# A change to a kernel

A Trainium2 kernel in raw Bass. Each change is traced through the code before it is run; then its result is given, and at the end why.

## The inputs

From the reference program:

~~~python
kernel_name = 'mk_conv_seq_d2_conv_nhwc128_r4_c4fa64'
~~~

The reference program's inputs, by name, type and shape:

~~~text
x: float32 [1, 64, 64, 32]
L0_conv_tm_ln_in_w: float32 [2, 32]
L0_conv_tm_ln_in_b: float32 [2, 32]
L0_conv_tm_ap_w: float32 [2, 32, 32]
L0_conv_tm_ap_b: float32 [2, 32]
L0_conv_tm_ag_w: float32 [2, 32, 32]
L0_conv_tm_ag_b: float32 [2, 32]
L0_conv_tm_bp_w: float32 [2, 32, 32]
L0_conv_tm_bp_b: float32 [2, 32]
L0_conv_tm_bg_w: float32 [2, 32, 32]
L0_conv_tm_bg_b: float32 [2, 32]
L0_conv_tm_g_w: float32 [2, 32, 32]
L0_conv_tm_g_b: float32 [2, 32]
L0_conv_tm_lnout_w: float32 [2, 32]
L0_conv_tm_lnout_b: float32 [2, 32]
L0_conv_tm_zo_w: float32 [2, 32, 32]
L0_conv_tm_zo_b: float32 [2, 32]
L0_conv_ta_ln_w: float32 [2, 32]
L0_conv_ta_ln_b: float32 [2, 32]
L0_conv_ta_q_w: float32 [2, 32, 128]
L0_conv_ta_k_w: float32 [2, 32, 128]
L0_conv_ta_v_w: float32 [2, 32, 128]
L0_conv_ta_b_w: float32 [2, 32, 4]
L0_conv_ta_g_w: float32 [2, 32, 128]
L0_conv_ta_g_b: float32 [2, 128]
L0_conv_ta_o_w: float32 [2, 128, 32]
L0_conv_ta_o_b: float32 [2, 32]
L0_conv_pt_ln_w: float32 [32]
L0_conv_pt_ln_b: float32 [32]
L0_conv_pt_1_w: float32 [32, 128]
L0_conv_pt_1_b: float32 [128]
L0_conv_pt_2_w: float32 [128, 32]
L0_conv_pt_2_b: float32 [32]
L1_conv_w1: float32 [32, 8]
L1_conv_b1: float32 [8]
L1_conv_gamma: float32 [8]
L1_conv_beta: float32 [8]
L1_conv_mean: float32 [8]
L1_conv_var: float32 [8]
L1_conv_w2: float32 [8, 200]
L1_conv_b2: float32 [200]
~~~

## The kernel

This version passes the check below. Parts that the changes do not touch are left out, as marked.

~~~python
from contextlib import ExitStack
import concourse.bass as bass
from concourse import mybir
ALU = mybir.AluOpType
ACT = mybir.ActivationFunctionType
F32 = mybir.dt.float32
F32R = mybir.dt.float32r
AX_X = mybir.AxisListType.X
N = 64
C = 32
GB = 128 // C
RB = N // GB
F = RB * N
HALF = F // 2
HB = RB // 2
H = 4
# ... lines 17 to 21 left out
PW = N + 2 * PAD
# ... lines 23 to 29 left out
for _n in ("pt_w", "pt_b", "pt_b2", "fold_tm0", "fold_tm1", "fold_pt", "bn_b1", "bn_gamma", "bn_beta", "bn_mean", "bn_var",
           "tm0_gb", "tm1_gb", "ta0_gb", "ta1_gb",
           "eps5", "eps5x16", "eps3", "mask_g0", "mask_g1", "lo_z", "lo_w", "lo_q", "lo_pair", "lo_row"):
# ... lines 33 to 35 left out
TAW = 2 * 128 + GB * H + C
CONST = ("center", "mean", "ident", "bdscale", "pair")
def build_program(nc, z_rows, z_cols, vecs, consts, selrow, tm_w, tm_rows, ta_w, ta_qk, pt_w, inv_w1, inv_w2, out):
    with ExitStack() as ctx:
        def sb(name, cols, dt=F32, parts=128):
# ... lines 41 to 47 stand in the diff
        def shared(name):
            for norm in NORMS:
                if name == norm + "_xn":
                    return "ln_xn", 2 * [n for n in NORMS if n not in LN_BIAS_FOLDED].index(norm)
                if name.startswith(norm + "_"):
                    return "ln_" + name[len(norm) + 1:], 2 * NORMS.index(norm)
            for kind in ("tm", "ta"):
                if name[:2] == kind and name[2] in "01" and name[3] == "_":
                    return kind + name[3:], int(name[2]) * RAISES.get(name[4:], 2)
            return name, 0
        def sig(name):
            name = shared(name)[0]
            if name not in signals:
                signals[name] = ctx.enter_context(nc.semaphore(name))
            return signals[name]
        def at(name, count):
            return shared(name)[1] + count
        psum = ctx.enter_context(nc.psum_tensor("psum", [128, 8 * HALF], F32))
        bank = [psum[:, i * HALF:(i + 1) * HALF] for i in range(8)]
        z0R = sb("z0R", F)
        z0T = sb("z0T", F)
# ... lines 69 to 72 left out
        taw = sb("taw", 2 * TAW)
        ptw = sb("ptw", 4 * 128 + C)
        ivw1 = sb("ivw1", 128)
        def V(name):
            return vec[:, VEC[name]:VEC[name] + 1]
# ... lines 78 to 83 left out
        pairr = sb("pairr", 128, F32R)
        wyh = sb("wyh", 2 * H * 128)
        wohalf = sb("wohalf", 2 * C)
        identr = sb("identr", 128, F32R)
# ... lines 88 to 91 left out
        ab = sb("ab", RB * 128)
        vals = sb("vals", 8 * HALF)
        gth = sb("gth", GB * F)
        og = sb("og", GB * F)
        braw = sb("braw", H * N)
        bhi = sb("bhi", H * N, F32R)
        bst = sb("bst", 2 * H * N, F32R)
        mx = sb("mx", 16 * 8, F32R)
        rsum = sb("rsum", 16 * 8)
        rinv = sb("rinv", 16 * 8)
        NE = 4
        soft = sb("soft", 8 * HALF)
        E_ = [soft[:, i * HALF:(i + 1) * HALF] for i in range(NE)]
        PN = [soft[:, i * HALF:(i + 1) * HALF] for i in (4, 5)]
        PT = [soft[:, i * HALF:(i + 1) * HALF] for i in (6, 7)]
        lnroom = sb("lnroom", 4 * F)
        sq, logv, rstd, xn = [[room[:, i * F:(i + 1) * F] for room in (lnroom, Y)] for i in range(4)]
        x = sb("x", F)
        y = sb("y", F)
        gate = sb("gate", F)
        gateR = sb("gateR", F)
        th = sb("th", F)
        xg = gateR
        abth = soft[:, 4 * HALF:5 * HALF]
# ... lines 116 to 122 stand in the diff
        z2R = sb("z2R", F)
        z2T, z4T, z3T = z0R, z0T, z1R
        perm = [vals[:, 0:F], vals[:, F:2 * F], gate]
        arrive = [vals[:, 2 * F:3 * F], vals[:, 3 * F:4 * F], z1T]
        qk = soft[0:32, 0:2 * 2 * H * 128]
        rowraw = gate[0:4, 0:4 * C]
# ... lines 129 to 131 left out
        hid = [og[:, i * HALF:(i + 1) * HALF] for i in range(8)]
        xpad = soft[:, 0:PH * PW]
        zr = x
        zhi = gateR[:, :].bitcast(F32R)
        zst = sb("zst", F, F32R)
        NPROD, NSUM = 8, 4
        prod = [gth[:, i * F:(i + 1) * F] for i in range(4)] + [vals[:, i * F:(i + 1) * F] for i in range(4)]
# ... lines 139 to 145 stand in the diff
            return ap.rearrange("p (n r g) -> p n g r", n=HB, g=GB)
        def sorted_cols(ap):
            return ap.rearrange("p (n g r) -> p n g r", n=HB, g=GB)
        xpad_v = xpad[:, :].rearrange("p (a b) -> p a b", b=PW)
        def window(ch, dr, dn):
            r0 = PAD + HB * ch + dr
            return xpad_v[:, r0:r0 + HB, PAD + dn:PAD + dn + N]
        def rows8(ap):
            return ap.rearrange("p (a b) -> p a b", b=N)
        AB_BANKS = ((4, 5, 6, 7), (0, 1, 2, 3))
        T_ORDER = (0, 2, 1, 3)
        def unit_parts(b):
            return bank[b].rearrange("p (r a k) -> p r a k", a=2, k=C)
        TILES = 16
        LAG_T, LAG_A, LAG_G, LAG_OUT = 3, 4, 5, 6
# ... lines 161 to 175 stand in the diff
            return buf.rearrange("p (n r) -> p n r", r=RB)[:, :, 4 * m:4 * m + 4]
        TAP_ORDER = sorted(range(TAPS), key=lambda p: (p % KS != PAD, p))
        HEAD_SINGLES, PAIRS = 1, 12
        SUMS = [(i,) for i in range(HEAD_SINGLES)]
# ... lines 180 to 183 left out
        def kern_banks(i):
            return psum[:, (2 + 2 * (i % 3)) * HALF:(4 + 2 * (i % 3)) * HALF]
# ... lines 186 to 201 left out
        def _(sp):
            for ch in range(2):
                sp.dma_start(half(z0R, ch), z_rows[:, ch * HALF:(ch + 1) * HALF]).then_inc(sig(f"in_z0R_{ch}"), 16)
            sp.dma_start(tmw[:, 0:768], tm_w[:, 0:768]).then_inc(sig("in_tmw"), 16)
            sp.dma_start(z0T[:, :], z_cols).then_inc(sig("in_z0T"), 16)
            sp.wait_ge(sig("in_tmw"), at("in_tmw", 16))
            sp.dma_start(cst[:, 256:], consts[:, 256:]).then_inc(sig("in_const"), 16)
            sp.dma_start(tmw[:, 768:], tm_w[:, 768:]).then_inc(sig("in_tmw1"), 16)
            sp.dma_start(ptw[:, :], pt_w).then_inc(sig("in_ptw"), 16)
            sp.wait_ge(sig("tm0_ab"), at("tm0_ab", 8))
            sp.dma_start(taw[:, :], ta_w).then_inc(sig("in_taw"), 16)
            sp.dma_start(ivw1[:, :], inv_w1).then_inc(sig("in_ivw1"), 16)
            sp.dma_start(qk[:, :], ta_qk).then_inc(sig("in_qk"), 16)
            sp.dma_start(ivw2raw, inv_w2).then_inc(sig("in_ivw2"), 16)
            def relayout(i, name):
                sp.wait_ge(sig(f"{name}_permuted"), at(f"{name}_permuted", 1))
                sp.dma_start(hop[i][:, :], perm[i][:, :]).then_inc(sig(f"{name}_hop"), 16)
                sp.wait_ge(sig(f"{name}_hop"), at(f"{name}_hop", 16))
                for g in range(GB):
                    sp.dma_start(arrive[i][g * C:(g + 1) * C, :].rearrange("c (s f) -> c s f", s=GB),
                                 hop[i][:, g * RB * RB:(g + 1) * RB * RB].rearrange("(s c) f -> c s f", s=GB),
                                 ).then_inc(sig(f"{name}_arrived"), 16)
# ... lines 224 to 238 stand in the diff
            for ch in range(2):
                sp.wait_ge(sig("inv_result"), at("inv_result", ch + 1))
                sp.dma_start(out[:, ch * HALF:(ch + 1) * HALF], half(res, ch)).then_inc(sig("stored"), 16)
            sp.wait_ge(sig("stored"), at("stored", 32))
        @block.gpsimd
        def _(pool):
            pool.memset(selraw[:, :], 0.0).then_inc(sig("sel_zero"), 1)
            pool.wait_ge(sig("sel_zero"), at("sel_zero", 1))
            for ch in range(2):
                pool.dma_start(selraw[2 * ch:2 * ch + 2, N * ch:N * ch + N], selrow[:, 0:N]).then_inc(sig("in_rows"), 16)
# ... lines 249 to 255 left out
            def settle(i, name, dst, is_gate=False):
# ... lines 257 to 259 left out
                if is_gate:
                    op = pool.tensor_scalar(dst, src, 0.5, 0.5, ALU.mult, ALU.add)
# ... lines 262 to 268 left out
            def attention(st):
                def opened(ch):
                    for g in range(GB):
                        pool.wait_ge(sig(f"{st}_g_act"), at(f"{st}_g_act", GB * ch + g + 1))
                        part = gth[:, g * F + ch * HALF:g * F + (ch + 1) * HALF]
                        pool.tensor_scalar(part, part, 1.0, 1.0, ALU.mult, ALU.add).then_inc(sig(f"{st}_opened"), 1)
                opened(0)
                for t in range(1, TILES + LAG_G):
                    if t <= TILES:
                        u = t - 1
                        pool.wait_ge(sig(f"{st}_rinv"), at(f"{st}_rinv", u + 1))
                        if u >= 2:
                            pool.wait_ge(sig(f"{st}_ptrans"), at(f"{st}_ptrans", u - 1))
                        pool.tensor_tensor(
                            PN[u % 2][:, :].rearrange("p (a k) -> p a k", k=N),
# ... lines 284 to 290 stand in the diff
                        m, g = tile_of(u)
                        pos = slice(g * F + 4 * m * N, g * F + 4 * (m + 1) * N)
                        if u < TILES - 1:
                            pool.wait_ge(sig(f"{st}_opened"), at(f"{st}_opened", GB * (m // 2) + g + 1))
                            pool.wait_ge(sig(f"{st}_avout"), at(f"{st}_avout", u + 1))
                            pool.tensor_tensor(og[:, pos], gth[:, pos], avout[u % 2], ALU.mult).then_inc(sig(f"{st}_og"), 1)
            permute(2, "z2", z2R, "tm1_z")
            settle(2, "z2", z2T)
            attention("ta0")
            attention("ta1")
            pool.wait_ge(sig("ta1_probs"), at("ta1_probs", TILES))
            pool.memset(xpad[:, :], 0.0).then_inc(sig("xpad_zero"), 1)
            for i in range(PAIRS):
# ... lines 304 to 307 left out
                pool.tensor_tensor(psums[i % NSUM], prod[SUMS[j][0] % NPROD], prod[SUMS[j][1] % NPROD], ALU.add).then_inc(sig("inv_sum"), 1)
        @block.scalar
        def _(act):
            def squares(name):
                src, dst, sset, cb, vb, w, eps = LN[name]
                for ch in range(2):
                    act.wait_ge(sig(f"{name}_centered"), at(f"{name}_centered", ch + 1))
                    nc.scalar.activation(half(sq[sset], ch), bank[cb[ch]][:, :], ACT.Square).then_inc(sig(f"{name}_sq"), 1)
            def log_variance(name, ch):
                src, dst, sset, cb, vb, w, eps = LN[name]
                act.wait_ge(sig(f"{name}_var"), at(f"{name}_var", ch + 1))
                nc.scalar.activation(half(logv[sset], ch), bank[vb[ch]][:, :], ACT.Ln, bias=V(eps)).then_inc(sig(f"{name}_logv"), 1)
            def inverse_deviation(name, ch):
                sset = LN[name][2]
                act.wait_ge(sig(f"{name}_logv"), at(f"{name}_logv", ch + 1))
                nc.scalar.activation(half(rstd[sset], ch), half(logv[sset], ch), ACT.Exp, scale=-0.5).then_inc(sig(f"{name}_rstd"), 1)
# ... lines 324 to 340 left out
            nc.scalar.activation(bnscale[:, 0:1], V("bn_var"), ACT.Ln, bias=V("eps3")).then_inc(sig("bn_log"), 1)
# ... lines 342 to 359 left out
            def t_out(st):
                for b in (0, 1):
# ... lines 362 to 365 left out
                    nc.scalar.activation(tP[:, :].rearrange("m (n g c) -> m c g n", g=GB, c=C)[:, 8 * b:8 * b + 8],
                                         bank[b][0:64, :].rearrange("m (c g n) -> m c g n", c=8, g=GB),
                                         ACT.Copy).then_inc(sig(f"{st}_tP_act"), 1)
            def t_back(st):
                act.wait_ge(sig(f"{st}_ttr"), at(f"{st}_ttr", 1))
                nc.scalar.activation(sorted_cols(half(tB, 0)), raw_cols(bank[6][:, :]), ACT.Copy).then_inc(sig(f"{st}_tB_act"), 1)
# ... lines 372 to 385 left out
            nc.scalar.preload_act_table_set("natural_log_exp_and_others")
            t_out("tm1")
            t_back("tm1")
# ... lines 389 to 404 stand in the diff
                                             ACT.Copy).then_inc(sig(f"{st}_v_act"), 1)
                def gate(ch, g):
                    act.wait_ge(sig(f"{st}_gates"), at(f"{st}_gates", GB * ch + g + 1))
                    nc.scalar.activation(gth[:, g * F + ch * HALF:g * F + (ch + 1) * HALF], bank[GBANKS[ch][g]], ACT.Tanh,
                                         bias=halfgb[:, 2 + s:3 + s], scale=0.5).then_inc(sig(f"{st}_g_act"), 1)
                def exponentials(t):
                    act.wait_ge(sig(f"{st}_lowered"), at(f"{st}_lowered", t + 1))
                    if t >= NE:
                        act.wait_ge(sig(f"{st}_probs"), at(f"{st}_probs", t - NE + 1))
                    nc.scalar.activation(E_[t % NE], bank[t % 4], ACT.Exp).then_inc(sig(f"{st}_exp"), 1)
                def transposed_out(u):
# ... lines 416 to 418 left out
                    nc.scalar.activation(PT[u % 2], bank[T_BANK], ACT.Copy).then_inc(sig(f"{st}_PT"), 1)
                def values_out(u):
                    act.wait_ge(sig(f"{st}_av"), at(f"{st}_av", u + 1))
                    if u >= 2:
# ... lines 423 to 437 stand in the diff
            attention("ta1", 1)
            layer_norm("pt_ln", False)
            act.wait_ge(sig("folded"), 1)
# ... lines 441 to 444 left out
            for ch in range(2):
                act.wait_ge(sig("inv_zproj"), at("inv_zproj", ch + 1))
                nc.scalar.activation(half(zr, ch), bank[2 + ch][:, :], ACT.Relu, bias=bnscale[:, 3:4],
                                     scale=bnscale[:, 2:3]).then_inc(sig("inv_zr"), 1)
            for ch in range(2):
                act.wait_ge(sig("inv_acc"), len(SUMS))
                nc.scalar.activation(half(res, ch), bank[ch][:, :], ACT.Copy).then_inc(sig("inv_result"), 1)
        @block.vector
        def _(dve):
            def layer_norm(name):
                src, dst, sset, cb, vb, w, eps = LN[name]
                if name in LN_BIAS_FOLDED:
                    for ch in range(2):
                        dve.wait_ge(sig(f"{name}_rstd"), at(f"{name}_rstd", ch + 1))
                        nc.vector.scalar_tensor_tensor(half(dst, ch), bank[cb[ch]], V(w + "_w"), half(rstd[sset], ch),
                                                       ALU.mult, ALU.mult).then_inc(sig(f"{name}_x"), 1)
                    return
                for ch in range(2):
                    dve.wait_ge(sig(f"{name}_rstd"), at(f"{name}_rstd", ch + 1))
                    nc.vector.tensor_tensor(half(xn[sset], ch), bank[cb[ch]][:, :], half(rstd[sset], ch),
                                            ALU.mult).then_inc(sig(f"{name}_xn"), 1)
                    dve.wait_ge(sig(f"{name}_xn"), at(f"{name}_xn", ch + 1))
                    nc.vector.tensor_scalar(half(dst, ch), half(xn[sset], ch), V(w + "_w"), V(w + "_b"),
                                            ALU.mult, ALU.add).then_inc(sig(f"{name}_x"), 1)
            nc.vector.memset(sq[0][:, 0:256], 0.0).then_inc(sig("blank"), 1)
            dve.wait_ge(sig("in_vec"), at("in_vec", 16))
            nc.vector.tensor_scalar(halfgb[:, :], vec[:, VEC["tm0_gb"]:VEC["tm0_gb"] + 4], 0.5, None, ALU.mult).then_inc(sig("halfgb"), 1)
# ... lines 472 to 475 left out
            nc.vector.scalar_tensor_tensor(rows[:, :], rowhi.bitcast(F32), V("lo_row")[0:4, :], rowraw[:, :],
                                           ALU.mult, ALU.add).then_inc(sig("rows_ready"), 1)
            layer_norm("tm0_ln")
            def score_weights():
                for s in range(2):
                    dve.wait_ge(sig("qk_product"), at("qk_product", s + 1))
                    nc.vector.tensor_tensor(wyh[:, s * 512:(s + 1) * 512].rearrange("p (h m) -> p h m", h=H),
                                            bank[6 + s][:, :].rearrange("p (h m) -> p h m", h=H),
                                            K("bdscale").unsqueeze(1).broadcast_to([128, H, 128]), ALU.mult).then_inc(sig("wyh_ready"), 1)
            def attention_constants():
                dve.wait_ge(sig("in_const"), at("in_const", 16))
                nc.vector.tensor_copy(pairr[:, :], K("pair")).then_inc(sig("pair_ready"), 1)
                nc.vector.tensor_copy(identr[:, :], K("ident")).then_inc(sig("pair_ready"), 1)
# ... lines 489 to 492 left out
            def other_weights():
                dve.wait_ge(sig("w2_hi"), at("w2_hi", 1))
                nc.vector.scalar_tensor_tensor(w2s[:, :], w2hi.bitcast(F32), V("lo_w"), ivw2raw,
                                               ALU.mult, ALU.add).then_inc(sig("w2_ready"), 1)
            def attention_weights():
# ... lines 498 to 503 left out
                nc.vector.tensor_tensor(bnscale[:, 0:1], V("bn_b1"), V("bn_mean"), ALU.subtract).then_inc(sig("bn_b"), 1)
                dve.wait_ge(sig("bn_b"), at("bn_b", 2))
                nc.vector.scalar_tensor_tensor(bnscale[:, 3:4], bnscale[:, 0:1], bnscale[:, 2:3], V("bn_beta"),
                                               ALU.mult, ALU.add).then_inc(sig("bn_ready"), 1)
            def ab_product(st):
                for hb in range(2):
                    for g in range(GB):
                        u = GB * hb + g
                        dve.wait_ge(sig(f"{st}_abtanh"), at(f"{st}_abtanh", u + 1))
                        nc.vector.scalar_tensor_tensor(
                            ab[:, :].rearrange("p (r g k) -> p r g k", g=GB, k=C)[:, HB * hb:HB * hb + HB, g, :],
                            abth[:, (u % 2) * 256:(u % 2) * 256 + 256].rearrange("p (r k) -> p r k", k=C), 1.0,
                            unit_parts(AB_BANKS[hb][g])[:, :, 0, :], ALU.add, ALU.mult).then_inc(sig(f"{st}_ab"), 1)
            def tm_rest(st, s, g, zres, znew, others, weights):
# ... lines 518 to 521 left out
                if st == "tm0":
                    dve.wait_ge(sig("bias_products"), 1)
                    nc.vector.tensor_tensor(folded[:, :], bank[7][:, 0:3], vec[:, VEC["fold_tm0"]:VEC["fold_tm0"] + 3],
                                            ALU.add).then_inc(sig("folded"), 1)
                dve.wait_ge(sig(f"{st}_ttr"), at(f"{st}_ttr", 2))
                nc.vector.tensor_copy(sorted_cols(half(tB, 1)), raw_cols(bank[7][:, :])).then_inc(sig(f"{st}_tB_dve"), 1)
# ... lines 528 to 531 left out
                if st == "tm0":
                    for ch in range(2):
                        dve.wait_ge(sig("tm0_gtanh"), at("tm0_gtanh", ch + 1))
                        nc.vector.tensor_scalar(half(gate, ch), half(th, ch), 0.5, 0.5, ALU.mult, ALU.add).then_inc(sig("tm0_gate"), 1)
# ... lines 536 to 541 left out
                for ch in range(2):
                    dve.wait_ge(sig(f"{st}_zo"), at(f"{st}_zo", ch + 1))
                    nc.vector.scalar_tensor_tensor(half(upd, ch), bank[6 + ch][:, :], folded[:, s:s + 1], half(g, ch),
                                                   ALU.add, ALU.mult).then_inc(sig(f"{st}_upd"), 1)
                for ch in range(2):
                    dve.wait_ge(sig(f"{st}_upd"), at(f"{st}_upd", ch + 1))
                    nc.vector.tensor_tensor(half(znew, ch), half(upd, ch), half(zres, ch), ALU.add).then_inc(sig(f"{st}_z"), 1)
            ab_product("tm0")
            tm_rest("tm0", 0, gate, z0T, z1T, (), involution_weights)
# ... lines 551 to 553 left out
            def attention(st, s, zres, znew, others, part_of):
# ... lines 555 to 557 left out
                def residual(m):
                    for name in others if m == 0 else ():
                        dve.wait_ge(sig(name), at(name, 1))
                    dve.wait_ge(sig(f"{st}_oproj"), at(f"{st}_oproj", m + 1))
                    src = bank[OUT_BANK][:, 0:256]
                    if part_of is cols_of:
# ... lines 564 to 581 stand in the diff
                                              bank[VBANKS[ch][g]]).then_inc(sig(f"{st}_v_dve"), 1)
                def maximum(t):
# ... lines 584 to 600 stand in the diff
                        pos = slice(g * F + 4 * m * N, g * F + 4 * (m + 1) * N)
                        dve.wait_ge(sig(f"{st}_opened"), at(f"{st}_opened", 8))
                        dve.wait_ge(sig(f"{st}_av"), at(f"{st}_av", TILES))
                        nc.vector.tensor_tensor(
                            og[:, pos].rearrange("p (i a q) -> p a i q", i=2, a=2),
                            gth[:, pos].rearrange("p (i a q) -> p a i q", i=2, a=2), av_pairs(), ALU.mult).then_inc(sig(f"{st}_og"), 1)
                    if t >= LAG_OUT and (t - LAG_OUT) % GB == GB - 1:
                        residual((t - LAG_OUT) // GB)
            attention_weights()
            attention("ta0", 0, z2T, z3T, ("z2_settled",), cols_of)
            attention("ta1", 1, z3T, z4T, (), rows_of)
            layer_norm("pt_ln")
            def relu(n):
                dve.wait_ge(sig("pt_hproj"), at("pt_hproj", n + 1))
                nc.vector.tensor_scalar(hid[n], bank[4 + n % 4], folded[:, 2:3], 0.0, ALU.add, ALU.max).then_inc(sig("pt_hdve"), 1)
            def padded_result(ch):
                dve.wait_ge(sig("xpad_zero"), at("xpad_zero", 1))
                dve.wait_ge(sig("pt_hused"), at("pt_hused", ch + 1))
                nc.vector.scalar_tensor_tensor(window(ch, 0, 0), rows8(bank[ch][:, :]), V("pt_b2"), rows8(half(z4T, ch)),
                                               ALU.add, ALU.add).then_inc(sig("pt_z"), 1)
# ... lines 621 to 626 left out
            for ch in range(2):
                dve.wait_ge(sig("inv_zr"), at("inv_zr", ch + 1))
                nc.vector.tensor_copy(half(zhi, ch), half(zr, ch)).then_inc(sig("inv_zhi"), 1)
                dve.wait_ge(sig("inv_zhi"), at("inv_zhi", ch + 1))
                nc.vector.scalar_tensor_tensor(half(zst, ch), half(zhi, ch).bitcast(F32), V("lo_z"), half(zr, ch),
                                               ALU.mult, ALU.add).then_inc(sig("inv_zst"), 1)
            for i, p in enumerate(TAP_ORDER):
# ... lines 634 to 644 left out
                nc.vector.scalar_tensor_tensor(rows8(prod[i % NPROD]), rows8(kern_banks(i)),
                                               vec[:, VEC["b2"] + p:VEC["b2"] + p + 1],
                                               xpad_v[:, p % KS:p % KS + RB, p // KS:p // KS + N],
                                               ALU.add, ALU.mult).then_inc(sig("inv_prod"), 1)
        @block.tensor
        def _(pe):
            mm = nc.tensor.matmul
# ... lines 652 to 654 left out
            def centre(name, waits):
                src, dst, sset, cb, vb, w, eps = LN[name]
                for ch in range(2):
                    for who, count in waits[ch]:
                        pe.wait_ge(sig(who), at(who, count))
                    mm(bank[cb[ch]], K("center"), half(src, ch), start=name not in LN_OF_SUM, stop=True,
                       skip_group_check=True).then_inc(sig(f"{name}_centered"), 1)
# ... lines 662 to 679 left out
            def query_key_products():
                pe.wait_ge(sig("in_qk"), at("in_qk", 16))
                for s in range(2):
                    for h in range(H):
                        q0 = s * 1024 + h * 128
                        last = mm(bank[6 + s][:, h * 128:(h + 1) * 128], qk[:, q0:q0 + 128], qk[:, q0 + 512:q0 + 640], start=True, stop=True)
# ... lines 686 to 695 left out
            def ab_projections(st, s, hb):
# ... lines 697 to 699 left out
                for r in range(HB):
                    for ch in range(2):
                        for g in range(GB):
                            r0 = (HB * hb + r) * N
                            w0 = s * 768 + g * 128
                            w = tmw[C * g:C * g + C, w0:w0 + 128].rearrange("p (a h k) -> p a h k", h=2, k=C)[:, :, ch, :]
                            last = mm(bank[AB_BANKS[hb][g]][N * ch:N * ch + N, 2 * C * r:2 * C * r + 2 * C].rearrange("p (a k) -> p a k", k=C),
# ... lines 707 to 713 left out
            def triangle(st, lhs_kind, between):
                pe.wait_ge(sig(f"{st}_ab"), at(f"{st}_ab", 8))
                for c in [hf * CH + cc for cc in range(CH) for hf in range(2)]:
# ... lines 717 to 721 left out
                    last = mm(bank[c // 8][0:64, (c % 8) * N:(c % 8 + 1) * N].rearrange("p (g r) -> p g r", g=GB),
                              kept[:, :, lhs_kind * CH + cc], moved[:, :, :, (1 - lhs_kind) * CH + cc], start=True, stop=True)
                    if c % 8 == 7:
                        last.then_inc(sig(f"{st}_t"), 1)
            def triangle_back(st, s, in_gap):
                if st == "tm0":
# ... lines 728 to 731 left out
                    for tm in range(2):
                        mm(bank[7][:, tm:tm + 1], tmw[:, tm * 768 + 640:tm * 768 + 768], V(f"tm{tm}_lnout_b"), start=True, stop=True,
                           skip_group_check=True)
                    mm(bank[7][:, 2:3], ptw[0:C, 0:128], V("pt_b")[0:C, :], start=True, stop=True,
                       skip_group_check=True).then_inc(sig("bias_products"), 1)
# ... lines 737 to 741 left out
                for n in range(RB):
                    if n == HB:
                        pe.wait_ge(sig("folded"), 1)
                    last = nc.tensor.transpose(bank[6 + n // HB][:, (n % HB) * N:(n % HB + 1) * N],
                                               tP[:, n * 128:(n + 1) * 128], K("ident")[0:64, 0:64])
                    if n % HB == HB - 1:
                        last.then_inc(sig(f"{st}_ttr"), 1)
                layer_norm(f"{st}_lno", ([(f"{st}_tB_act", 1)], [(f"{st}_tB_dve", 1)]), 1)
                in_gap()
                for ch in range(2):
                    pe.wait_ge(sig(f"{st}_lno_x"), at(f"{st}_lno_x", ch + 1))
                    mm(bank[6 + ch][:, :], tmw[:, s * 768 + 640:s * 768 + 768], half(y, ch), start=True, stop=True).then_inc(sig(f"{st}_zo"), 1)
# ... lines 754 to 778 left out
            triangle_back("tm1", 1, in_gap)
            def attention(st, s, swap, ln_waits):
                w0 = s * TAW
                layer_norm(f"{st}_ln", ln_waits, 0 if s == 0 else None)
# ... lines 783 to 801 stand in the diff
                            last = mm(bank[VBANKS[ch][g]][:, 128 * j:128 * j + 128], x[C * g:C * g + C, r * N:(r + 2) * N], taw[C * g:C * g + C, w0:w0 + 128],
                                      start=True, stop=True, skip_group_check=True)
                            if j == 3:
                                last.then_inc(sig(f"{st}_vproj"), 1)
                def gates(ch):
                    for g in range(GB):
                        mm(bank[GBANKS[ch][g]], taw[C * g:C * g + C, w0 + 128:w0 + 256], x[C * g:C * g + C, ch * HALF:(ch + 1) * HALF],
# ... lines 809 to 815 stand in the diff
                                m, g = tile_of(t)
                                r = 4 * m + 2 * i2 + a
                                last = mm(bank[t % 4][64 * i2:64 * i2 + 64, :].rearrange("p (h a k) -> p h a k", h=H, a=2)[:, :, a, :],
                                          x[C * g:C * g + C, r * N:(r + 1) * N],
                                          Y[C * g:C * g + C, :].rearrange("p (h f) -> p h f", h=H)[:, :, r * N:(r + 1) * N],
# ... lines 821 to 841 stand in the diff
                    pe.wait_ge(sig(f"{st}_og"), at(f"{st}_og", 4 * m + 4))
                    if m == 0:
                        pe.wait_ge(sig(f"{st}_g_act"), at(f"{st}_g_act", 6))
                    else:
                        pe.wait_ge(sig(f"{st}_znew"), at(f"{st}_znew", m))
                    for b in range(GB):
                        if swap:
                            q = og[:, :].rearrange("p (g r q) -> p q g r", g=GB, r=RB)[:, b * RB:(b + 1) * RB, :, 4 * m:4 * m + 4]
                        else:
                            q = rows_of(og[:, b * F:(b + 1) * F], m)
# ... lines 852 to 859 stand in the diff
                        else:
                            pe.wait_ge(sig(f"{st}_PT"), at(f"{st}_PT", u))
                        pe.wait_ge(sig(f"{st}_probs"), at(f"{st}_probs", u + 1))
                        for h in range(H):
# ... lines 864 to 874 stand in the diff
                        pe.wait_ge(sig(f"{st}_PT"), at(f"{st}_PT", u + 1))
                        if u == 0:
                            pe.wait_ge(sig(f"{st}_g_act"), at(f"{st}_g_act", 8))
                        else:
                            pe.wait_ge(sig(f"{st}_avout"), at(f"{st}_avout", u))
                        for i2 in range(2):
                            v0 = value_block(m, g, i2)
                            for a in range(2):
                                for h in range(H):
                                    last = mm(bank[AV_BANK + a][C * h:C * h + C, 64 * i2:64 * i2 + 64],
                                              vals[64 * a:64 * a + 64, v0 + C * h:v0 + C * h + C],
# ... lines 886 to 892 stand in the diff
                        out_projection((t - LAG_OUT) // GB)
            attention("ta0", 0, True, ([("tm1_upd", 1)], [("tm1_upd", 2)]))
            attention("ta1", 1, False, ([("ta0_znew", 4)], []))
            layer_norm("pt_ln", ([("ta1_znew", 2)], [("ta1_znew", 4)]))
            pe.wait_ge(sig("in_ptw"), at("in_ptw", 16))
            def hidden(ns):
                for n in ns:
# ... lines 900 to 902 left out
                    mm(bank[4 + n % 4], ptw[:, (n % 4) * 128:(n % 4 + 1) * 128], half(x, n // 4), start=True, stop=True,
                       ).then_inc(sig("pt_hproj"), 1)
            def second_layer(ch):
                pe.wait_ge(sig("pt_hact"), 2 * ch + 2)
                pe.wait_ge(sig("pt_hdve"), 2 * ch + 2)
                for g in range(GB):
                    last = mm(bank[ch][C * g:C * g + C, :], ptw[:, 512:512 + C], hid[4 * ch + g], start=True, stop=True,
                              skip_group_check=True)
                last.then_inc(sig("pt_hused"), 1)
# ... lines 912 to 915 left out
            for ch in range(2):
# ... lines 917 to 919 left out
                mm(rows8(bank[2 + ch][:, :]), ivw1[:, :], window(ch, 0, 0), start=True, stop=True).then_inc(sig("inv_zproj"), 1)
# ... lines 921 to 923 left out
            LAG = 2
            kern = 0
            for j in range(len(SUMS) + LAG):
                while kern < TAPS and (j >= len(SUMS) or kern <= SUMS[j][-1]):
# ... lines 928 to 930 left out
                    for ch in range(2):
                        pe.wait_ge(sig("inv_zst"), ch + 1)
                        last = mm(half(kern_banks(kern), ch), w2s[:, p * 128:(p + 1) * 128], half(zst, ch), start=True, stop=True)
                    last.then_inc(sig("inv_kern"), 1)
# ... lines 935 to 944 left out
                for ch in range(2):
                    last = mm(bank[ch], K("ident"), half(term, ch), start=(j == LAG), stop=(j == len(SUMS) + LAG - 1))
                last.then_inc(sig("inv_acc"), 1)
# ... lines 948 to 1028 left out
        args.append(nc.dram_tensor(name, v.shape, F32, kind="ExternalInput").ap())
# ... lines 1030 to 1033 left out
~~~

## The check

Each version is built for the chip and then run in the instruction-level simulator with its race detector on. The run must end, and the outputs must be finite and agree with the reference within bounds. A version can fail by a data race, a semaphore race, a deadlock, NaN or inf, wrong values, a read of memory that it has not written, or a refusal by the build. The simulator fills memory that was never written with NaN and refuses most reads of bytes that still belong to an earlier tile. The race detector takes semaphore waits and drains, with what follows from them, as order. Queue order serves between TensorE's matmuls and transposes, except in the row-tile case below; on another engine it does not order a compute instruction's write after an earlier compute instruction's read, whatever the distance. It also counts as data races, when nothing orders them, two engines on one PSUM bank and 32-partition quadrant, reads included; two matmuls from different row tiles of one tiling mode into one bank and quadrant; and two Pool instructions in which different Q7 cores both read or both write the same 16 partitions, the cores being counted from each operand's start partition. A wait on an engine's compute instruction covers its earlier compute instructions. Most reads of SBUF or PSUM bytes last written under another tensor's name are refused, padding included.

## Change 1, to the kernel above

~~~diff
--- before.py
+++ after.py
@@ -41,7 +41,7 @@
             return ctx.enter_context(nc.sbuf_tensor(name, [parts, cols], dt))
         signals = {}
         NORMS = ("tm0_ln", "tm0_lng", "tm0_lno", "tm1_ln", "tm1_lno", "ta0_ln", "ta1_ln", "pt_ln")
-        RAISES = {"abproj": 8, "abtanh": 8, "ab": 8, "t": 4, "tB_act": 1, "tB_dve": 1, "bhi": 1, "braw": 32, "bias_hop": 16,
+        RAISES = {"abproj": 8, "abtanh": 8, "ab": 8, "t": 4, "tB_act": 1, "tB_dve": 1, "bhi": 1,
                   "yproj": 8, "y_act": 4, "y_dve": 4, "vproj": 8, "v_act": 4, "v_dve": 4, "gates": 8, "g_act": 8, "opened": 8, "znew": 4, "oproj": 4}
         RAISES.update({k: 16 for k in ("scores", "max", "lowered", "exp", "sum", "rinv", "probs", "ptrans", "PT", "av", "og")})
         RAISES["avout"] = 15
@@ -116,7 +116,6 @@
         tP = og[0:64, 0:2 * F]
         tB = og[:, 2 * F:3 * F]
         upd = og[:, 3 * F:4 * F]
-        brow = y[0:16, :]
         avout = [y[:, i * 256:(i + 1) * 256] for i in range(2)]
         z1T = sb("z1T", F)
         z1R = sb("z1R", F)
@@ -139,7 +138,6 @@
         psums = [lnroom[:, i * F:(i + 1) * F] for i in range(NSUM)]
         res = Y[:, 0:F]
         hop = [nc.dram_tensor(f"hop{i}", (128, F), F32, kind="Internal").ap() for i in range(3)]
-        bias_hop = [nc.dram_tensor(f"bias_hop{i}", (GB * H, F), F32, kind="Internal").ap() for i in range(2)]
         def half(buf, ch):
             return buf[:, ch * HALF:(ch + 1) * HALF]
         def raw_cols(ap):
@@ -161,15 +159,21 @@
         QUADS = 4
         def tile_of(t):
             return t // GB, t % GB
-        YBANKS = ((2, 3, 6, 7), (0, 1, 4, 5))
-        VBANKS = ((2, 3, 6, 7), (0, 1, 4, 5))
-        GBANKS = ((2, 3, 6, 7), (4, 5, 6, 7))
+        YBANKS = ((0, 1, 6, 7), (4, 5, 6, 7))
+        VBANKS = ((2, 3, 4, 5), (4, 5, 6, 7))
+        GBANKS = ((4, 5, 6, 7), (4, 5, 6, 7))
+        BIAS_BANK = 2
         T_BANK, OUT_BANK, AV_BANK = 4, 5, 6
         def value_block(m, g, i2):
             return ((m // 2) * GB + g) * HALF + ((m % 2) * 2 + i2) * 128
         def av_pairs():
             return psum[:, AV_BANK * HALF:(AV_BANK + 2) * HALF].rearrange("p (a f) -> p a f", a=2)[:, :, 0:128].rearrange(
                 "p a (i q) -> p a i q", i=2)
+        def bias_part(par):
+            return psum[64 * par:64 * par + 64, BIAS_BANK * HALF:(BIAS_BANK + GB) * HALF].rearrange("k (g f) -> k g f", g=GB)[
+                :, :, 0:HB * H].rearrange("k g (j h) -> k g j h", h=H)
+        def bias_rows(dup, par):
+            return braw[64 * dup:64 * dup + 64, :].rearrange("k (h g j a) -> k a g j h", h=H, g=GB, a=2)[:, par]
         def rows_of(buf, m):
             return buf[:, 4 * m * N:4 * (m + 1) * N]
         def cols_of(buf, m):
@@ -224,15 +228,6 @@
             relayout(0, "z1")
             relayout(1, "gate1")
             relayout(2, "z2")
-            def attention(st, s):
-                sp.wait_ge(sig(f"{st}_brow"), at(f"{st}_brow", 2))
-                sp.dma_start(bias_hop[s][:, :], brow).then_inc(sig(f"{st}_bias_hop"), 16)
-                sp.wait_ge(sig(f"{st}_bias_hop"), at(f"{st}_bias_hop", 16))
-                for part in range(2):
-                    sp.dma_start(braw[part * N:(part + 1) * N, :].rearrange("q (h k) -> q h k", h=H),
-                                 bias_hop[s].rearrange("(h g) (r k) -> (g r) h k", h=H, k=N)).then_inc(sig(f"{st}_braw"), 16)
-            attention("ta0", 0)
-            attention("ta1", 1)
             sp.wait_ge(sig("pt_z"), at("pt_z", 2))
             sp.dma_start(xpad_v[C:128, 0:PAD, :], xpad_v[0:128 - C, RB:RB + PAD, :]).then_inc(sig("halo"), 16)
             sp.dma_start(xpad_v[0:128 - C, PAD + RB:PH, :], xpad_v[C:128, PAD:2 * PAD, :]).then_inc(sig("halo"), 16)
@@ -284,7 +279,7 @@
                             E_[u % NE][:, :].rearrange("p (a k) -> p a k", k=N),
                             rinv[:, 8 * u:8 * u + 8].unsqueeze(2).broadcast_to([128, 8, N]), ALU.mult,
                         ).then_inc(sig(f"{st}_probs"), 1)
-                    if t == 4:
+                    if t == 3:
                         opened(1)
                     if t >= LAG_G:
                         u = t - LAG_G
@@ -389,16 +384,15 @@
             layer_norm("tm1_lno", False, loaded=True)
             def attention(st, s):
                 layer_norm(f"{st}_ln", loaded=s == 0)
-                for ch in range(2):
-                    act.wait_ge(sig(f"{st}_bproj"), at(f"{st}_bproj", ch + 1))
-                    nc.scalar.activation(brow[:, ch * HALF:(ch + 1) * HALF], bank[4 + ch][0:16, :],
-                                         ACT.Copy).then_inc(sig(f"{st}_brow"), 1)
-                for ch in range(2):
+                act.wait_ge(sig(f"{st}_bproj"), at(f"{st}_bproj", 2))
+                for dup in range(2):
+                    nc.scalar.activation(bias_rows(dup, 0), bias_part(0), ACT.Copy).then_inc(sig(f"{st}_b_act"), 1)
+                def factors_out(ch):
                     for h in (0, 2):
                         act.wait_ge(sig(f"{st}_yproj"), at(f"{st}_yproj", 4 * ch + h + 1))
                         nc.scalar.activation(half(Y[:, h * F:(h + 1) * F], ch), bank[YBANKS[ch][h]],
                                              ACT.Copy).then_inc(sig(f"{st}_y_act"), 1)
-                for ch in range(2):
+                def values_from(ch):
                     for g in (0, 2):
                         act.wait_ge(sig(f"{st}_vproj"), at(f"{st}_vproj", 4 * ch + g + 1))
                         nc.scalar.activation(vals[:, (4 * ch + g) * HALF:(4 * ch + g + 1) * HALF], bank[VBANKS[ch][g]],
@@ -423,15 +417,23 @@
                         act.wait_ge(sig(f"{st}_og"), at(f"{st}_og", u - 1))
                     nc.scalar.activation(
                         avout[u % 2][:, :].rearrange("p (i a q) -> p a i q", i=2, a=2), av_pairs(), ACT.Copy).then_inc(sig(f"{st}_avout"), 1)
+                factors_out(0)
+                values_from(0)
                 for g in range(GB):
                     gate(0, g)
-                for t in range(TILES + LAG_A):
-                    if LAG_T <= t < TILES + LAG_T:
+                exponentials(0)
+                exponentials(1)
+                factors_out(1)
+                exponentials(2)
+                exponentials(3)
+                values_from(1)
+                for g in range(GB):
+                    gate(1, g)
+                for t in range(LAG_T, TILES + LAG_A):
+                    if t < TILES + LAG_T:
                         transposed_out(t - LAG_T)
-                    if t < TILES:
+                    if GB <= t < TILES:
                         exponentials(t)
-                    if t < GB:
-                        gate(1, t)
                     if LAG_A <= t < TILES + LAG_A - 1:
                         values_out(t - LAG_A)
             attention("ta0", 0)
@@ -564,18 +566,22 @@
                         src = src.rearrange("p (n r) -> p n r", r=4)
                     nc.vector.scalar_tensor_tensor(part_of(znew, m), src, V(f"{st}_ob"), part_of(zres, m),
                                                    ALU.add, ALU.add).then_inc(sig(f"{st}_znew"), 1)
-                for ch in range(2):
+                dve.wait_ge(sig(f"{st}_bproj"), at(f"{st}_bproj", 2))
+                for dup in range(2):
+                    nc.vector.tensor_copy(bias_rows(dup, 1), bias_part(1)).then_inc(sig(f"{st}_b_dve"), 1)
+                dve.wait_ge(sig(f"{st}_b_act"), at(f"{st}_b_act", 2))
+                dve.wait_ge(sig(f"{st}_b_dve"), at(f"{st}_b_dve", 2))
+                nc.vector.tensor_copy(bhi[:, :], braw[:, :]).then_inc(sig(f"{st}_bhi"), 1)
+                dve.wait_ge(sig(f"{st}_bhi"), at(f"{st}_bhi", 1))
+                for again in range(2):
+                    nc.vector.scalar_tensor_tensor(bst[:, :].rearrange("p (h a q) -> p h a q", h=H, a=2)[:, :, again, :],
+                                                   bhi[:, :].bitcast(F32).rearrange("p (h q) -> p h q", h=H), V("lo_pair"),
+                                                   braw[:, :].rearrange("p (h q) -> p h q", h=H), ALU.mult, ALU.add).then_inc(sig(f"{st}_bst"), 1)
+                def factors_out(ch):
                     for h in (1, 3):
                         dve.wait_ge(sig(f"{st}_yproj"), at(f"{st}_yproj", 4 * ch + h + 1))
                         nc.vector.tensor_copy(half(Y[:, h * F:(h + 1) * F], ch), bank[YBANKS[ch][h]]).then_inc(sig(f"{st}_y_dve"), 1)
-                dve.wait_ge(sig(f"{st}_braw"), at(f"{st}_braw", 32))
-                nc.vector.tensor_copy(bhi[:, :], braw[:, :]).then_inc(sig(f"{st}_bhi"), 1)
-                dve.wait_ge(sig(f"{st}_bhi"), at(f"{st}_bhi", 1))
-                for again in range(2):
-                    nc.vector.scalar_tensor_tensor(bst[:, :].rearrange("p (h a k) -> p h a k", h=H, a=2)[:, :, again, :],
-                                                   bhi[:, :].bitcast(F32).rearrange("p (h k) -> p h k", h=H), V("lo_pair"),
-                                                   braw[:, :].rearrange("p (h k) -> p h k", h=H), ALU.mult, ALU.add).then_inc(sig(f"{st}_bst"), 1)
-                for ch in range(2):
+                def values_from(ch):
                     for g in (1, 3):
                         dve.wait_ge(sig(f"{st}_vproj"), at(f"{st}_vproj", 4 * ch + g + 1))
                         nc.vector.tensor_copy(vals[:, (4 * ch + g) * HALF:(4 * ch + g + 1) * HALF],
@@ -584,17 +590,28 @@
                     dve.wait_ge(sig(f"{st}_scores"), at(f"{st}_scores", t + 1))
                     nc.vector.tensor_reduce(mx[:, 8 * t:8 * t + 8], bank[t % 4].rearrange("p (a k) -> p a k", k=N), AX_X, ALU.max,
                                             negate=True).then_inc(sig(f"{st}_max"), 1)
-                maximum(0)
-                for t in range(TILES + LAG_OUT):
-                    if t + 1 < TILES:
+                def total(u):
+                    dve.wait_ge(sig(f"{st}_exp"), at(f"{st}_exp", u + 1))
+                    nc.vector.tensor_reduce(rsum[:, 8 * u:8 * u + 8], E_[u % NE].rearrange("p (a k) -> p a k", k=N),
+                                            AX_X, ALU.add).then_inc(sig(f"{st}_sum"), 1)
+                    dve.wait_ge(sig(f"{st}_sum"), at(f"{st}_sum", u + 1))
+                    nc.vector.reciprocal(rinv[:, 8 * u:8 * u + 8], rsum[:, 8 * u:8 * u + 8]).then_inc(sig(f"{st}_rinv"), 1)
+                factors_out(0)
+                values_from(0)
+                for t in range(4):
+                    maximum(t)
+                total(0)
+                factors_out(1)
+                total(1)
+                maximum(4)
+                maximum(5)
+                total(2)
+                values_from(1)
+                for t in range(LAG_T, TILES + LAG_OUT):
+                    if 6 <= t + 1 < TILES:
                         maximum(t + 1)
-                    if 1 <= t <= TILES:
-                        u = t - 1
-                        dve.wait_ge(sig(f"{st}_exp"), at(f"{st}_exp", u + 1))
-                        nc.vector.tensor_reduce(rsum[:, 8 * u:8 * u + 8], E_[u % NE].rearrange("p (a k) -> p a k", k=N),
-                                                AX_X, ALU.add).then_inc(sig(f"{st}_sum"), 1)
-                        dve.wait_ge(sig(f"{st}_sum"), at(f"{st}_sum", u + 1))
-                        nc.vector.reciprocal(rinv[:, 8 * u:8 * u + 8], rsum[:, 8 * u:8 * u + 8]).then_inc(sig(f"{st}_rinv"), 1)
+                    if 4 <= t <= TILES:
+                        total(t - 1)
                     if t == TILES + LAG_A - 1:
                         u = TILES - 1
                         m, g = tile_of(u)
@@ -783,19 +800,20 @@
                 if s == 0:
                     query_key_products()
                 pe.wait_ge(sig("in_taw"), at("in_taw", 16))
+                pe.wait_ge(sig(f"{st}_ln_logv"), at(f"{st}_ln_logv", 2))
                 for ch in range(2):
                     pe.wait_ge(sig(f"{st}_ln_x"), at(f"{st}_ln_x", ch + 1))
-                    mm(bank[4 + ch][0:16, :], taw[:, w0 + 256:w0 + 272], half(x, ch), start=True, stop=True).then_inc(sig(f"{st}_bproj"), 1)
-                for ch in range(2):
+                    for j in range(4 * ch, 4 * ch + 4):
+                        for g in range(GB):
+                            last = mm(bank[BIAS_BANK + g][:, H * j:H * j + H], x[C * g:C * g + C, 2 * j * N:(2 * j + 2) * N],
+                                      taw[C * g:C * g + C, w0 + 256 + g:w0 + 272 + g - GB + 1:GB], start=True, stop=True, skip_group_check=True)
+                    last.then_inc(sig(f"{st}_bproj"), 1)
+                def factors(ch):
                     for h in range(H):
-                        if ch == 1 and YBANKS[ch][h] >= 4:
-                            pe.wait_ge(sig(f"{st}_brow"), at(f"{st}_brow", YBANKS[ch][h] - 3))
-                        pe.wait_ge(sig("wyh_ready"), at("wyh_ready", 2 if s == 1 or h == 3 else 1))
+                        pe.wait_ge(sig("wyh_ready"), at("wyh_ready", 2))
                         mm(bank[YBANKS[ch][h]], wyh[:, s * 512 + h * 128:s * 512 + (h + 1) * 128], half(x, ch),
                            start=True, stop=True).then_inc(sig(f"{st}_yproj"), 1)
                 def values(ch):
-                    pe.wait_ge(sig(f"{st}_y_act"), at(f"{st}_y_act", 2 * ch + 2))
-                    pe.wait_ge(sig(f"{st}_y_dve"), at(f"{st}_y_dve", 2 * ch + 2))
                     for j in range(4):
                         for g in range(GB):
                             r = 8 * ch + 2 * j
@@ -809,7 +827,9 @@
                            start=True, stop=True, skip_group_check=True).then_inc(sig(f"{st}_gates"), 1)
                 def scores(p):
                     for t in (2 * p, 2 * p + 1):
-                        mm(bank[t % 4], pairr[:, :], bst[:, :], start=True, stop=False, skip_group_check=True)
+                        for h in range(H):
+                            mm(bank[t % 4][:, 128 * h:128 * h + 128], bst[:, 128 * h:128 * h + 128], pairr[:, :], start=h == 0, stop=False,
+                               skip_group_check=True)
                     for a in range(2):
                         for i2 in range(2):
                             for t in (2 * p, 2 * p + 1):
@@ -821,21 +841,39 @@
                                           start=False, stop=False, skip_group_check=True)
                                 if a == 1 and i2 == 1:
                                     last.then_inc(sig(f"{st}_scores"), 1)
+                def lower(t):
+                    pe.wait_ge(sig(f"{st}_max"), at(f"{st}_max", t + 1))
+                    mm(bank[t % 4].rearrange("p (a k) -> p a k", k=N), identr[:, :],
+                       mx[:, 8 * t:8 * t + 8].unsqueeze(2).broadcast_to([128, 8, N]),
+                       start=False, stop=True, skip_group_check=True).then_inc(sig(f"{st}_lowered"), 1)
+                factors(0)
+                pe.wait_ge(sig(f"{st}_b_act"), at(f"{st}_b_act", 2))
+                pe.wait_ge(sig(f"{st}_b_dve"), at(f"{st}_b_dve", 2))
                 values(0)
-                values(1)
+                pe.wait_ge(sig(f"{st}_bst"), at(f"{st}_bst", 2))
+                pe.wait_ge(sig("pair_ready"), at("pair_ready", 2))
+                pe.wait_ge(sig(f"{st}_y_act"), at(f"{st}_y_act", 2))
+                pe.wait_ge(sig(f"{st}_y_dve"), at(f"{st}_y_dve", 2))
+                scores(0)
                 pe.wait_ge(sig(f"{st}_v_act"), at(f"{st}_v_act", 2))
                 pe.wait_ge(sig(f"{st}_v_dve"), at(f"{st}_v_dve", 2))
                 gates(0)
-                pe.wait_ge(sig(f"{st}_bst"), at(f"{st}_bst", 2))
-                pe.wait_ge(sig("pair_ready"), at("pair_ready", 2))
-                pe.wait_ge(sig(f"{st}_v_act"), at(f"{st}_v_act", 3))
-                pe.wait_ge(sig(f"{st}_v_dve"), at(f"{st}_v_dve", 3))
-                scores(0)
-                pe.wait_ge(sig(f"{st}_g_act"), at(f"{st}_g_act", 2))
                 scores(1)
+                lower(0)
+                lower(1)
+                pe.wait_ge(sig(f"{st}_g_act"), at(f"{st}_g_act", 4))
+                factors(1)
+                lower(2)
+                lower(3)
+                pe.wait_ge(sig(f"{st}_exp"), at(f"{st}_exp", 2))
+                scores(2)
+                pe.wait_ge(sig(f"{st}_y_act"), at(f"{st}_y_act", 4))
+                pe.wait_ge(sig(f"{st}_y_dve"), at(f"{st}_y_dve", 4))
+                values(1)
+                pe.wait_ge(sig(f"{st}_exp"), at(f"{st}_exp", 4))
+                scores(3)
                 pe.wait_ge(sig(f"{st}_v_act"), at(f"{st}_v_act", 4))
                 pe.wait_ge(sig(f"{st}_v_dve"), at(f"{st}_v_dve", 4))
-                pe.wait_ge(sig(f"{st}_g_act"), at(f"{st}_g_act", 4))
                 gates(1)
                 def out_projection(m):
                     pe.wait_ge(sig("wo_ready"), at("wo_ready", 2))
@@ -852,8 +890,8 @@
                         last = mm(bank[OUT_BANK][C * b:C * b + C, 0:256], wohalf[:, s * C:(s + 1) * C], q,
                                   start=True, stop=True, skip_group_check=True)
                     last.then_inc(sig(f"{st}_oproj"), 1)
-                for t in range(TILES + LAG_OUT):
-                    if LAG_T <= t < TILES + LAG_T:
+                for t in range(LAG_T, TILES + LAG_OUT):
+                    if t < TILES + LAG_T:
                         u = t - LAG_T
                         if u == 0:
                             pe.wait_ge(sig(f"{st}_g_act"), at(f"{st}_g_act", 5))
@@ -864,11 +902,8 @@
                             last = nc.tensor.transpose(bank[T_BANK][:, 128 * h:128 * h + 128],
                                                        PN[u % 2][:, 128 * h:128 * h + 128], K("ident"))
                         last.then_inc(sig(f"{st}_ptrans"), 1)
-                    if t < TILES:
-                        pe.wait_ge(sig(f"{st}_max"), at(f"{st}_max", t + 1))
-                        mm(bank[t % 4].rearrange("p (a k) -> p a k", k=N), identr[:, :],
-                           mx[:, 8 * t:8 * t + 8].unsqueeze(2).broadcast_to([128, 8, N]),
-                           start=False, stop=True, skip_group_check=True).then_inc(sig(f"{st}_lowered"), 1)
+                    if GB <= t < TILES:
+                        lower(t)
                     if LAG_A <= t < TILES + LAG_A:
                         u = t - LAG_A
                         m, g = tile_of(u)
@@ -886,7 +921,7 @@
                                               PT[u % 2][64 * a:64 * a + 64, 128 * h + 64 * i2:128 * h + 64 * i2 + 64],
                                               start=True, stop=True, skip_group_check=True)
                         last.then_inc(sig(f"{st}_av"), 1)
-                    if t >= 2 and t % 2 == 0 and t + 3 < TILES:
+                    if t >= 6 and t % 2 == 0 and t + 3 < TILES:
                         pe.wait_ge(sig(f"{st}_exp"), at(f"{st}_exp", t))
                         scores(t // 2 + 1)
                     if t >= LAG_OUT and (t - LAG_OUT) % GB == GB - 1:
~~~

### Trace

1. The hunks in order.
- RAISES loses "braw" and "bias_hop"; the new b_act and b_dve take the default 2.
- brow, the DRAM bias_hop and the SP relay go.
- YBANKS becomes (0,1,6,7)/(4,5,6,7), VBANKS (2,3,4,5)/(4,5,6,7), GBANKS (4..7) twice. BIAS_BANK is 2; bias_part and bias_rows are new.
- Pool: opened(1) moves from t=4 to t=3.
- ACT: copies even bias rows, then a new order of factors, values, gates and exps 0-3; the loop starts at 3.
- DVE: copies odd bias rows, then bhi/bst, a new order, and total(u).
- PE: the bias goes to banks 2-5 in 128-partition form; scores take bst as stationary; lower(t) is a function; the order is new; scores in the loop start at t=6.

2. Bias values. For j, g the stationary is `x[C*g:C*g+C, 2*j*N:(2*j+2)*N]` (K=32, M=128). The moving slice is 256+g to 269+g step 4, giving 256+g, 260+g, 264+g, 268+g. The old reader took row (h g), so column h*4+g: the same four heads. Output row 64*par+k, column 4j+h, is r=2j+par. `bias_rows` puts it at column 64h+16g+2j+a, that is 64h+q with q=(g r), on partition k. So braw is now [k, (h q)], the transpose of before.

3. Do scores undo the transpose? Output row m=(a q) from `bst[:,128h:..]`, column n from `pairr`. The wanted layout is rows (i2 q), columns (h a k). The old product needed pairr to join p and m equal modulo 64. That matrix is symmetric, and now joins (dup k) to (a k), adding the hi and lo copies. `start=h == 0` clears the whole bank in all four quadrants; h=1..3 find the bits clear and overwrite, which the Trainium skill gives under PSUM has_written. Later row products add. Values agree.

4. Bias copies. Each has three free dimensions over four banks. ACT reads partitions 0-63, DVE 64-127, so the quadrants differ in each shared bank. Their braw writes are a=0 and a=1 columns, disjoint. DVE input starts at partition 64 and its output at 0 or 64, all quadrant starts. `bhi` reads after `b_act` 2 and `b_dve` 2. All 256 columns on both halves are written: 2 a × 4 g × 8 j × 4 h = 256.

5. Counts. bproj, b_act, b_dve and bst each rise by 2 per stage, matching the shared base 2*s. `ta0_ln_logv` resolves to ln_logv at 2*NORMS.index plus 2. No semaphore mixes engines.

6. Could the bias matmuls overwrite live LN banks? They write banks 2-5 after `ln_logv` 2 and, for ch 0, after `ln_x` 1. Log variances are read by then. If the centred bank of ch 1 were among 2-5, DVE would still be reading it. The LN table is left out. The old code wrote bank 4 after ln_x 1, so 4 is not cb[1]; it wrote 5, 2 and 3 only after ln_x 2. The printed lines show no conflict, but do not rule one out.

7. Row tiles. Bias bank 2+g takes row tile g, and values(0) puts g in 2+g: same tile. gates(0) puts tile 0 in bank 4 after tile 2; between them stand `v_act` 2 and `v_dve` 2. Scores t use tile t%4 in bank t%4; the bias term is K=128, another mode. values(1) on 4-7 follows y waits at 4, gates(1) v waits at 4.

8. Bank reuse on PE:
- factors(0) in 0,1,6,7: ln_x 2 has passed, and wyh_ready 2 frees 6,7 of the query-key product.
- values(0) in 2-5: waits b_act 2, b_dve 2, so both bias readers are done.
- scores(0) in 0,1: y_act 2, y_dve 2. gates(0) in 4-7: the y and v waits at 2 cover all four. scores(1) in 2,3: the same v waits.
- factors(1) in 4-7: g_act 4. scores(2) in 0,1: exp 2. scores(3) in 2,3: exp 4.
- loop: T_BANK 4 waits g_act 5, OUT 5 g_act 6, AV 6,7 g_act 8.
These hold.

9. Do scores(2) and (3) read Y not yet written? Tiles 4-7 have m=1, r=4..7, columns 256-511, half 0, already waited by y at 2. scores(4), m=2, needs half 1; y 4 was waited before values(1).

10. Deadlock, head. DVE: bst, y_dve 1-2, v_dve 1-2, max 0-3 (scores 4, from scores(1)), total(0) needing exp 1. ACT: y, v, four gates, exp 0 and 1 needing lowered 1, 2. PE gives those with max 1, 2, then waits g_act 4, which ACT reaches without exps. factors(1) feeds both. lower(2), lower(3) need max 4. DVE total(1) needs exp 2; max(4), max(5) need scores(2), which needs exp 2. total(2) needs exp 3, ACT after y_act 4. values(1) needs y_dve 4, issued before total(1). scores(3) needs exp 4, before ACT's values_from(1). gates(1) needs v_dve 4, after total(2). No circle.

11. Middle. Pool t=3 (u=2) waits rinv 3 from total(2) and ptrans 1; PE transposes u=0 at t=3 after g_act 5 and probs 1. Then opened(1) needs g_act 8, which ACT gives before its loop. PE t=4: PT 1, probs 2, lower(4) with max 5 done. DVE t=4: total(3) on exp 4; t=5: max(6), from scores(3), then total(4) on exp 5. PE t=6: lower(6) has max 7, then scores(4) waits exp 6, whose lowered 6 came at t=5.

12. Last trips. The loop scores run at t=6,8,10,12: p=4,5,6,7, tiles 8-15, exactly the rest. max(15) comes at t=14, total(15) at t=16, lower(15) at t=15. exponentials(4..15) follow 0-3 once each. All sixteen are served.

13. Second stage. braw, bhi and bst are rewritten after ta1 bproj 2, which follows ta0_znew 4 on DVE and all ta0 PE reads. E_ 0-3 rewrite without a probs wait, but the ta0 probabilities were consumed before znew 4. The removed brow freed y, now only avout there. The SP relay's waits fed only braw, and no remaining line waits on braw, brow or bias_hop.

14. Weighing: the layout is consistent, no wait cycle appears, and each reused bank has its wait. The riskiest new access is the bias writes into banks 2-5; `pe.wait_ge(sig(f"{st}_ln_logv"), ...2)` with the ln_x waits is what closes it, with the unseen centred banks as residue. The forecast is a pass, a data race there being the main alternative.

Verdict before the run: it passes the check (chance of passing: 80 in 100).

### Result

The version passed the check. It also gave the right result on a Trainium2 chip.

## Why change 1 passed

A near version failed with a data race:

~~~text
PsumBankConflict: PSUM bank conflict (core 0): PE WRITE(psum) and the earlier Activation READ(psum) both use PSUM bank 3, partitions 0-31, and nothing orders them: the earlier instruction is Activation instruction #65 and engine PE is only synchronized with Activation instructions through #64.
Prior Instruction I-516 : ACT Activation wait:S[ln_var]>=12 out=[dt.float32@lnroom_set+1536:[[4096, 128], [1, 512]]] in=[dt.float32@psum_set+1536:[[4096, 128], [1, 512]], dt.float32@vec_set+29:[[64, 128], [1, 1]], 1, 0] func=ActivationFunctionType.Ln  update:S[ln_logv]++1
[cut]
~~~

From that version to this one:

~~~diff
--- before.py
+++ after.py
@@ -386,6 +386,6 @@
                 layer_norm(f"{st}_ln", loaded=s == 0)
                 act.wait_ge(sig(f"{st}_bproj"), at(f"{st}_bproj", 2))
-                for par in range(2):
-                    nc.scalar.activation(bias_rows(par, par), bias_part(par), ACT.Copy).then_inc(sig(f"{st}_b_act"), 1)
+                for dup in range(2):
+                    nc.scalar.activation(bias_rows(dup, 0), bias_part(0), ACT.Copy).then_inc(sig(f"{st}_b_act"), 1)
                 def factors_out(ch):
                     for h in (0, 2):
@@ -568,6 +568,6 @@
                                                    ALU.add, ALU.add).then_inc(sig(f"{st}_znew"), 1)
                 dve.wait_ge(sig(f"{st}_bproj"), at(f"{st}_bproj", 2))
-                for par in range(2):
-                    nc.vector.tensor_copy(bias_rows(1 - par, par), bias_part(par)).then_inc(sig(f"{st}_b_dve"), 1)
+                for dup in range(2):
+                    nc.vector.tensor_copy(bias_rows(dup, 1), bias_part(1)).then_inc(sig(f"{st}_b_dve"), 1)
                 dve.wait_ge(sig(f"{st}_b_act"), at(f"{st}_b_act", 2))
                 dve.wait_ge(sig(f"{st}_b_dve"), at(f"{st}_b_dve", 2))
@@ -801,4 +801,5 @@
                     query_key_products()
                 pe.wait_ge(sig("in_taw"), at("in_taw", 16))
+                pe.wait_ge(sig(f"{st}_ln_logv"), at(f"{st}_ln_logv", 2))
                 for ch in range(2):
                     pe.wait_ge(sig(f"{st}_ln_x"), at(f"{st}_ln_x", ch + 1))
~~~

The weak place is the first bias projection. For `ch` 0 PE writes banks 2 to 5, `bank[BIAS_BANK + g]`, after `ln_x` has risen for half 0 only. ScalarE may still be reading half 1's variance. The near version lacked the `ln_logv` wait. Its message shows an Ln reading `psum` from element 1536, bank 3, into `lnroom` from 1536, with `ln_var` at 12. That is `ta0_ln` (NORMS index 5, base 10) for half 1. PE was synchronized through Activation #64, and this read is #65. `pe.wait_ge(sig(f"{st}_ln_logv"), at(f"{st}_ln_logv", 2))` now orders both variance reads before any bias write.

The deciding rule, from the check and the message, is that two engines on one bank and quadrant need an order. The Trainium skill's PSUM page says a collision is a hardware error.

The other two hunks likely remove a second conflict. Before, ACT and DVE each read `bias_part(0)` and then `bias_part(1)`, with nothing between them to order same-bank, same-quadrant reads. Now ACT reads partitions 0-63 and DVE 64-127. No run names that pair. `ln_x` still covers the centred banks, whose numbers are left out.

The trace in hindsight. The forecast was right. Step 6 decided it, naming the `ln_logv` wait, and step 4 closed the reader pair by quadrants. Step 5 says "No semaphore mixes engines": `{st}_og` is raised by Pool for 15 tiles and by DVE for the last; it is true of `bproj`, `b_act`, `b_dve` and `bst`. Step 13 says of `y` "now only avout there": `half(y, ch)` is also the operand of the `zo` matmuls, though outside attention. Step 6 rested on the left-out LN table and step 3 on an unseen `pair` matrix ("symmetric"). The pass settles in the simulator that the centred banks are ordered, and both it and the chip result support the values.

To carry over. When a projection is moved to new PSUM banks and starts after only the first half of a norm, check that the other half's reads of those banks by every engine are waited for, and that two engines draining the same bank of the result take different quadrants or are ordered.
